# A change to a kernel

A Trainium2 kernel in raw Bass for eight cores. Each change is traced through the code before it is run; then its result is given, and at the end why.

## The inputs

From the reference program:

~~~python
kernel_name = 'mk_conv_preact_d2_conv_nchw8_758457'
_drawn_inputs = setup_inputs
def setup_inputs(seed: int = 0):
    np.random.seed(seed)
    _w = jnp.asarray
    def _rec_inputs():
        import jax
        import jax.numpy as jnp
        _gk = jax.random.key(seed)
        x = 1.508e-05 + 1 * jax.random.normal(jax.random.fold_in(_gk, 1), (8, 8, 1024, 1024), jnp.float32)
        return x
    x = _rec_inputs()
    def _L0_conv_setup():
        import jax, jax.numpy as jnp
        from jax import lax
        import numpy as np
        K = 13
        SIGMA = 6.0
        C = 8
        PAD = K // 2
        def _scipy_gaussian_kernel_2d(kernel_size: int, sigma: float) -> np.ndarray:
            radius = int(4.0 * sigma + 0.5)
            x = np.arange(-radius, radius + 1, dtype=np.float64)
            g1d = np.exp(-0.5 / (sigma * sigma) * x * x)
            g1d /= g1d.sum()
            delta = np.zeros(kernel_size, dtype=np.float64)
            delta[kernel_size // 2] = 1.0
            padded = np.pad(delta, radius, mode='symmetric')
            k1d = np.convolve(padded, g1d, mode='valid')
            k2d = np.outer(k1d, k1d)
            return k2d.astype(np.float32)
        key = jax.random.key(seed)
        x = jax.random.normal(key, (8, C, 1024, 1024), dtype=jnp.float32)
        k2d = _scipy_gaussian_kernel_2d(K, SIGMA)
        w = jnp.tile(jnp.asarray(k2d)[None, None], (C, 1, 1, 1))
        return {'x': x, 'w': w}
    _L0_conv_all = _L0_conv_setup()
    _L0_conv_in = {k: v for k, v in _L0_conv_all.items() if k in ('w', )}
    del _L0_conv_all
    def _L1_conv_setup():
        import jax, jax.numpy as jnp
        import numpy as np
        from jax import lax
        TEMPERATURE = 1.0
        def binarize(w, temperature=TEMPERATURE):
            replace = jnp.clip(w, -1.0, 1.0)
            mean = jnp.mean(jnp.abs(w), axis=(-1, -2, -3), keepdims=True)
            binary = jnp.sign(jnp.clip(w / max(temperature, 0.0), -1.0, 1.0))
            return (lax.stop_gradient(binary - replace) + replace) * mean
        key = jax.random.key(seed)
        k1, k2, k3 = jax.random.split(key, 3)
        x = jax.random.normal(k1, (16, 8, 1024, 1024), dtype=jnp.float32)
        weight = jax.random.normal(k2, (8, 8, 3, 3), dtype=jnp.float32)
        bias = jax.random.normal(k3, (8,), dtype=jnp.float32)
        return {'x': x, 'weight': weight, 'bias': bias}
    _L1_conv_all = _L1_conv_setup()
    _L1_conv_in = {k: v for k, v in _L1_conv_all.items() if k in ('weight', 'bias', )}
    del _L1_conv_all
    return {
        "x": x,
        "L0_conv_w": _L0_conv_in["w"],
        "L1_conv_weight": _L1_conv_in["weight"],
        "L1_conv_bias": _L1_conv_in["bias"],
    }
def setup_inputs(seed=0):
    import zlib
    import numpy as np
    out = dict(_drawn_inputs(seed))
    spreads = {}
    factors = {'L0_conv_w': 24.349}
    for name, (base, spread) in spreads.items():
        noise = np.random.default_rng([zlib.crc32(name.encode()), seed]).standard_normal(out[name].shape)
        drawn = base * np.exp(spread * noise) if base else spread * noise
        out[name] = jnp.asarray(drawn.astype(out[name].dtype))
    for name, factor in factors.items():
        out[name] = (out[name] * factor).astype(out[name].dtype)
    return out
~~~

## The kernel

This version passes the check below. Parts that the changes do not touch are left out, as marked.

~~~python
CORES, C, H, W = 8, 8, 1024, 1024
NCH = C
GROUP_CH = 2
NG = NCH // GROUP_CH
P = 128
K0, PAD0 = 13, 6
RB, CB = 16, 8
A_OUT, J_OUT = H // RB, W // CB
J_IN = J_OUT + 2
CH = CB // 2
P_HALF = RB * CH
SUB = 3
TRIPLES = A_OUT // SUB
A_IN = A_OUT + 1
PARTS = 4
SUM, ALT, BELOW, ABOVE = range(PARTS)
BLK_W = 3 * P
NB = 2 * BLK_W
TAP_SPLIT = (RB - PAD0) * CB
NW = PARTS * BLK_W
XCOLS = A_IN * J_IN
EDGE = (H * W - (A_IN - 2) * RB * (J_IN - 3) * CB) // P
P_T = 8
A_T = SUB * P_T
TILES = -(-TRIPLES // P_T)
CHUNKS = NCH * TILES
GROUP_CHUNKS = GROUP_CH * TILES
STEPS = PARTS * TILES
PIECES = 2 * TILES
PIECE_ROWS = [A_T // 2 * n for n in range(PIECES - 1)]
PIECE_ROWS += [(PIECE_ROWS[-1] + A_IN) // 2, A_IN]
PX = P_T * J_IN
PY = P_T * J_OUT
ROW_ORDER = (1, 2, 0)
NBN = 16
UNIT_STEPS = (1, 2, 3, 2) * 4
WEIGHT_STEP = (8, 5)
RING = 6
LEAD = PARTS
SIGNS_CHUNK = CHUNKS - GROUP_CHUNKS
GSCALE = 16.0
WSCALE = 1024.0
EPS = 1e-5
WIN, STEP = 16, 14
NWIN = (H - WIN) // STEP + 1
UNITS = -(-NWIN // 2)
UN = 8
FIRST_PIECES = ((slice(0, 1), slice(0, CB // 2)), (slice(0, 1), slice(CB // 2, CB)), (slice(1, 2), slice(0, CB)))
def build(nc, xb, edge, band, w0, centre, bias0, band1, band1_edge, w1, bias1, gmask, y1, y2):
    from contextlib import ExitStack
    import concourse.bass as bass
    from concourse import mybir
    F32, F16 = mybir.dt.float32, mybir.dt.float16
    ALU, ACT, AX = mybir.AluOpType, mybir.ActivationFunctionType, mybir.AxisListType
    RADD = bass.bass_isa.ReduceOp.add
    def after(engine, signal, count):
        if count > 0:
            engine.wait_ge(signal, count)
    with ExitStack() as ctx:
        def sb(name, shape, dt=F32):
            return ctx.enter_context(nc.sbuf_tensor(name, shape, dt))
        def sem(name):
            return ctx.enter_context(nc.semaphore(name))
        acc = ctx.enter_context(nc.psum_tensor("acc", [P, 8, 512], F32))
# ... lines 65 to 82 left out
            half_sum[:, 0:GROUP_CH * K0 * K0], yst[:, 0:(NCH - GROUP_CH) * K0 * K0])]
        xbn = sb("xbn", [P, (2 * NBN + 1) * 6])
        mv, wmax, bias_c = sb("mv", [P, 2]), sb("wmax", [P, C]), sb("bias_c", [P, NCH])
        pool_gate, dve_gate, act_gate = sb("pool_gate", [P, 4]), sb("dve_gate", [P, 1]), sb("act_gate", [P, 1])
        msum, vpart, vsum, dev, var, root, rroot, twice, rsig, sigma, total = [
            sb(n, [P, 1]) for n in ("msum", "vpart", "vsum", "dev", "var", "root", "rroot", "twice", "rsig", "sigma",
                                    "total")]
        mean, unmean, unmean2 = [sb(n, [P, NG]) for n in ("mean", "unmean", "unmean2")]
        gain = [sb(f"gain{s}", [P, 1]) for s in range(2)]
# ... lines 92 to 96 left out
        UC = 2 * W
        JP = J_OUT + 2
# ... lines 99 to 108 left out
        w1s = sb("w1s", [P, C * 9])
        wabs, oscale, bias_p = sb("wabs", [P, 1]), sb("oscale", [P, 1]), sb("bias_p", [P, 1])
        mask = sb("mask", [P, NG])
        part_sums, all_sums = sb("part_sums", [P, 2 * NCH]), sb("all_sums", [P, 2 * NCH])
        own, own_sums, moments = sb("own", [P, NCH]), sb("own_sums", [P, 2 * NCH]), sb("moments", [P, 2])
        sel = sb("sel", [P, NG])
        mean_x, mean_y, vr, rt, rrt, tw, rs, gain_y, shift_n = [
# ... lines 116 to 119 left out
        const_loaded, w0_first_loaded, w0_rest_loaded = [
            sem(n) for n in ("const_loaded", "w0_first_loaded", "w0_rest_loaded")]
        signs_loaded = sem("signs_loaded")
        gate_ready, act_gate_ready = sem("gate_ready"), sem("act_gate_ready")
        wmax_ready, dve_step = sem("wmax_ready"), sem("dve_step")
        part_mean_ready, mean_summed, mean_ready = sem("part_mean_ready"), sem("mean_summed"), sem("mean_ready")
        part_var_ready, var_summed = sem("part_var_ready"), sem("var_summed")
        var_ready, root_ready, gain_ready = sem("var_ready"), sem("root_ready"), sem("gain_ready")
        wgain_ready, centre_added, whi_ready, wlo_ready, weights_ready = (
            sem("wgain_ready"), sem("centre_added"), sem("whi_ready"), sem("wlo_ready"), sem("weights_ready"))
        mixed_ready, centred, last_centred, last_row_ready = (
            sem("mixed_ready"), sem("centred"), sem("last_centred"), sem("last_row_ready"))
        hi_ready, lo_ready = sem("hi_ready"), sem("lo_ready")
        side_ready = [sem(f"side_ready{r}") for r in range(RING)]
        part_done, half_sum_ready, half_alt_ready, shared_ready, rows_ready, squared = (
            sem("part_done"), sem("half_sum_ready"), sem("half_alt_ready"), sem("shared_ready"), sem("rows_ready"),
            sem("squared"))
        y_stored = [sem(f"y_stored{s}") for s in range(2)]
        yin_loaded = [sem(f"yin_loaded{s}") for s in range(UN)]
        signs_ready, sums_ready, sums_done = sem("signs_ready"), sem("sums_ready"), sem("sums_done")
# ... lines 140 to 146 left out
        def has_last_row(n):
            return n % TILES == TILES - 1
        def triples(n, part):
            q = min(P_T, TRIPLES - P_T * (n % TILES))
            return q + 1 if part in (BELOW, ABOVE) and has_last_row(n) else q
        def part_rows(t, q):
            return t.rearrange("p (a j) -> p a j", j=J_IN)[:, 0:q, :]
        def part_source(n, part):
            q = triples(n, part)
            if part in (SUM, ALT):
                return part_rows(mixed[:, part * PX:(part + 1) * PX], q)
            return x_rows(n, 1 if part == BELOW else 0, q)
        def x_rows(n, d, q):
            a = A_T * (n % TILES) + d
            return xv[n // TILES % 3][:, a:a + SUB * (q - 1) + 1:SUB, :]
        def y_rows(n, i, q):
            s = n % 2
            tile = yst[:, s * SUB * PY:(s + 1) * SUB * PY].rearrange("p (a j) -> p a j", j=J_OUT)
            return tile[:, i:i + SUB * (q - 1) + 1:SUB, :]
        def middle_rows(t, q):
            return t[:, 0:q * J_OUT].rearrange("p (a j) -> p a j", j=J_OUT)
        def sums(part, q):
            banks = acc[:, 2 * part:2 * part + 2, :].rearrange("p b (a j) -> p (b a) j", j=J_OUT)
            return banks[:, 0:q, :]
        def own_triples(n, i):
            return len(range(A_T * (n % TILES) + i, min(A_T * (n % TILES + 1), A_OUT), SUB))
        def piece_of(k, n):
            return piece_loaded[k % 3][n], 16 * (k // 3 + 1)
        def tile_stored(n):
            return y_stored[n % 2], 16 * (n // 2 + 1)
        def windows(u):
            return range(min(2, NWIN - 2 * u))
        def unit_added(u):
            return added[u % UN], u // UN + 1
        def unit_stored(u):
            twice = (u % 4 == 0) + (u == UNITS - 1)
            return stored[u % 4], 16 * (u // 4 + 1 + twice)
        block = ctx.enter_context(nc.Block())
        @block.sync
        def _(sp):
            def load_piece(k, n):
                cols = slice(PIECE_ROWS[n] * J_IN, PIECE_ROWS[n + 1] * J_IN)
                sp.dma_start(xs[k % 3][:, cols], xb[k, :, cols]).then_inc(piece_loaded[k % 3][n], 16)
            def load_w0(dst, k0, k1, loaded):
                sp.dma_start(dst, w0[k0:k1].partition_broadcast(P)).then_inc(loaded, 16)
            def load_band(k):
                after(sp, wlo_ready, k)
                sp.dma_start(bandf[:], band[k]).then_inc(band_loaded, 16)
            def load_edge(g):
                sp.dma_start(edges[g % 2], edge[g]).then_inc(edge_loaded[g % 2], 16)
            def stack_side(m):
                r = m % RING
                sp.wait_ge(hi_ready, m + 1)
                sp.dma_start(side[r][0:P_HALF], hi[r][0:P_HALF]).then_inc(side_ready[r], 16)
                sp.wait_ge(lo_ready, m + 1)
                sp.dma_start(side[r][P_HALF:P], lo[r][0:P_HALF]).then_inc(side_ready[r], 16)
            def store_tile(n):
                k, t = divmod(n, TILES)
                s, q = n % 2, RB * A_T * t
                a = min(A_T, A_OUT - A_T * t)
                tile = yst[:, s * SUB * PY:s * SUB * PY + a * J_OUT]
                sp.wait_ge(rows_ready, SUB * (n + 1))
                rows = y1[k:k + 1, q:q + RB * a, :].rearrange("k (a r) w -> (k r) a w", r=RB)
                rows = rows.rearrange("r a (c j) -> r c a j", c=CB)
                rows = rows.rearrange("r c a j -> (r c) a j")
                sp.dma_start(rows, tile.rearrange("p (a j) -> p a j", a=a)).then_inc(y_stored[s], 16)
            def load_unit(u):
                s = u % UN
                if u >= UN:
                    sp.wait_ge(*unit_added(u - UN))
                for w in windows(u):
                    q = STEP * (2 * u + w)
                    sp.dma_start(yin[s][:, w * W:(w + 1) * W],
                                 y1[:, q:q + WIN, :].rearrange("c q w -> q c w")).then_inc(yin_loaded[s], 16)
# ... lines 221 to 249 left out
            LEAD_U = 6
            FIRST_UNITS = [PARTS * CHUNKS - back for back in (6, 5, 3, 2)]
# ... lines 252 to 290 left out
        def _(pool):
            def mix(n, part):
                q = triples(n, ALT)
                one, two = {SUM: (1, 2), ALT: (2, 1), BELOW: (3, 1), ABOVE: (0, 2)}[part]
                if part == SUM:
                    k, t = divmod(n, TILES)
                    for i in range(2 * t, min(2 * t + 3, PIECES)):
                        pool.wait_ge(*piece_of(k, i))
                if part in (SUM, ALT):
                    after(pool, lo_ready, PARTS * (n - 1) + part + 1)
                else:
                    pool.wait_ge(mixed_ready, PARTS * n + part)
                nc.gpsimd.tensor_tensor(part_source(n, part)[:, 0:q, :], x_rows(n, one, q), x_rows(n, two, q),
                                        ALU.add if part == SUM else ALU.subtract).then_inc(mixed_ready, 1)
            def add_halves(n):
                q = triples(n, ALT)
                total = middle_rows(half_alt, q)
                pool.wait_ge(half_alt_ready, n + 1)
                nc.gpsimd.tensor_tensor(total, total, middle_rows(half_sum, q), ALU.add).then_inc(shared_ready, 1)
            def reduce_mean(g):
                pool.wait_ge(part_mean_ready, g + 1)
                nc.gpsimd.tensor_tensor(pool_gate[:, 0:1], pool_gate[:, 1:2], pool_gate[:, 2:3], ALU.add)
                nc.gpsimd.partition_all_reduce(msum[:], mv[:, 0:1], P, RADD).then_inc(mean_summed, 1)
            def reduce_var(g):
                pool.wait_ge(part_var_ready, g + 1)
                nc.gpsimd.tensor_tensor(pool_gate[:, 0:1], pool_gate[:, 1:2], pool_gate[:, 2:3], ALU.add)
                nc.gpsimd.partition_all_reduce(vsum[:], vpart[:], P, RADD).then_inc(var_summed, 1)
            nc.gpsimd.memset(pool_gate[:], 0.0).then_inc(gate_ready, 1)
            pool.wait_ge(gate_ready, 1)
            for n in range(CHUNKS):
                g, first = divmod(n, GROUP_CHUNKS)
                k, t = divmod(n, TILES)
                if first == 0 and g >= 1:
                    reduce_mean(g)
                mix(n, SUM)
                if n == 0:
                    mix(n, ALT)
                    reduce_mean(0)
                if first == 0:
                    reduce_var(g)
                    if n >= 2:
                        add_halves(n - 2)
                if n == 0:
                    mix(n, BELOW)
                if n >= 1:
                    mix(n, ALT)
                if n >= 1:
                    mix(n, BELOW)
                if n >= 2 and first:
                    add_halves(n - 2)
                mix(n, ABOVE)
            add_halves(CHUNKS - 2)
            add_halves(CHUNKS - 1)
            pool.wait_ge(sums_ready, 1)
            nc.gpsimd.partition_all_reduce(all_sums[:], part_sums[:], P, RADD).then_inc(sums_done, 1)
        @block.tensor
        def _(pe):
            for m in range(PARTS * CHUNKS):
                n, part = divmod(m, PARTS)
                k, r, q = n // TILES, m % RING, triples(n, part)
                if part == SUM:
                    after(pe, half_sum_ready, n)
                    pe.wait_ge(weights_ready, 4 * k + 1)
                elif part == ALT:
                    after(pe, half_alt_ready, n)
                    after(pe, rows_ready, SUB * (n - 1) + 1 if n >= 1 else 0)
                    pe.wait_ge(weights_ready, 4 * k + 4)
                elif n >= 1:
                    pe.wait_ge(rows_ready, SUB * (n - 1) + part)
                pe.wait_ge(lo_ready, m + 1)
                own = triples(n, ALT) if part == BELOW else q
                products = [(part, r, slice(a, min(a + 4, own))) for a in (0, 4)]
                if part == ABOVE and has_last_row(n):
                    products.append((BELOW, (m - 1) % RING, slice(q - 1, q)))
                for wt, srcs in ((whi, (hi, lo)), (wlo, (hi,))):
                    if part == SUM and wt is wlo:
                        pe.wait_ge(weights_ready, 4 * k + 3)
                    for j in range(2):
                        for src in srcs:
                            for of, ring, rows in products:
                                w = of * BLK_W + j * P
                                nc.tensor.matmul(sums(part, q)[:, rows, :], wt[k % 2][:, w:w + P],
                                                 part_rows(src[ring], q)[:, rows, j:j + J_OUT],
                                                 start=(j == 0 and wt is whi and src is hi and of == part), stop=False)
                pe.wait_ge(side_ready[r], 32 * (m // RING + 1))
                for wt in (whi, wlo):
                    for of, ring, rows in products[::-1]:
# ... lines 378 to 381 left out
                mm.then_inc(part_done, 1)
            pe.wait_ge(signs_ready, 1)
            pe.wait_ge(half_sum_ready, CHUNKS)
            pe.wait_ge(half_alt_ready, CHUNKS)
            pe.wait_ge(rows_ready, SUB * CHUNKS)
            def convolve(u, wins, halves=(0, 1), first_halves=False):
                for tap in (1, 0, 2):
                    wt = sign[:, tap * P:(tap + 1) * P]
                    if first_halves and tap != 1:
                        pe.wait_ge(first_split_ready, 1)
                    for win in wins:
                        for part in range(2):
                            src = u_parts[u % 4][:, win, part]
                            first, last = tap == 1 and part == 0, tap == 2 and part == 1
                            for half in halves:
                                if first_halves and tap == 1:
                                    pe.wait_ge((first_hi_ready, first_lo_ready)[part], half + 1)
                                out = acc[:, 4 * (u % 2) + 2 * win + half, :]
                                c0, c1 = 4 * half, 4 * half + 4
                                if tap == 0 and half == 0:
                                    nc.tensor.matmul(out[:, J_OUT:], wt, src[:, 0:3, 1:1 + J_OUT],
                                                     start=False, stop=False)
                                    mm = nc.tensor.matmul(out[:, 0:J_OUT], wt, src[:, CB - 1, 0:J_OUT],
                                                          start=False, stop=False)
                                elif tap == 2 and half == 1:
                                    nc.tensor.matmul(out[:, 0:3 * J_OUT], wt, src[:, 5:8, 1:1 + J_OUT],
                                                     start=False, stop=False)
                                    mm = nc.tensor.matmul(out[:, 3 * J_OUT:], wt, src[:, 0, 2:2 + J_OUT],
                                                          start=False, stop=last)
                                else:
                                    mm = nc.tensor.matmul(out, wt, src[:, c0 + tap - 1:c1 + tap - 1, 1:1 + J_OUT],
                                                          start=first, stop=last)
                return mm
            convolve(0, (0,), first_halves=True)
            pe.wait_ge(u_split_ready, 1)
            convolve(0, (1,)).then_inc(u_conv_done, 1)
            for u in range(1, UNITS):
                pe.wait_ge(u_split_ready, u + 1)
                if u >= 2:
                    pe.wait_ge(*unit_added(u - 2))
                if u + 1 < UNITS:
                    convolve(u, windows(u)).then_inc(u_conv_done, 1)
# ... lines 424 to 427 left out
        def _(act):
            def take_root(g):
                act.wait_ge(var_ready, g + 1)
                nc.scalar.activation(root[:], var[:], ACT.Sqrt).then_inc(root_ready, 1)
            def centre_sum(n):
                g = n // GROUP_CHUNKS
                act.wait_ge(mixed_ready, PARTS * n + SUM + 1)
                act.wait_ge(mean_ready, g + 1)
                src = part_source(n, SUM)
                nc.scalar.activation(src, src, ACT.Identity, bias=unmean2[:, g:g + 1]).then_inc(centred, 1)
            def centre_last_rows(n):
                k, g = n // TILES, n // GROUP_CHUNKS
                rows = xv[k % 3][:, A_IN - 2:A_IN, :]
                nc.scalar.activation(rows, rows, ACT.Identity, bias=unmean[:, g:g + 1]).then_inc(last_centred, 1)
                act.wait_ge(last_centred, k + 1)
# ... lines 443 to 455 left out
            def copy_half_sum(n):
                k, q = n // TILES, triples(n, SUM)
                act.wait_ge(part_done, PARTS * n + SUM + 1)
                if n >= 1:
                    act.wait_ge(shared_ready, n)
                    act.wait_ge(rows_ready, SUB * (n - 1) + 1)
                nc.scalar.activation(middle_rows(half_sum, q), sums(SUM, q), ACT.Identity, bias=level[:, k:k + 1],
                                     scale=half_scale[:, k:k + 1]).then_inc(half_sum_ready, 1)
            def copy_half_alt(n):
                k, q = n // TILES, triples(n, ALT)
                act.wait_ge(part_done, PARTS * n + ALT + 1)
                after(act, rows_ready, SUB * n)
                nc.scalar.activation(middle_rows(half_alt, q), sums(ALT, q), ACT.Identity,
                                     scale=half_scale[:, k:k + 1]).then_inc(half_alt_ready, 1)
            def finish_last_row(n):
                k, q = n // TILES, triples(n, ABOVE)
                act.wait_ge(part_done, PARTS * n + ABOVE + 1)
                act.wait_ge(rows_ready, SUB * n + 1)
                nc.scalar.activation(y_rows(n, 0, q)[:, q - 1, :], sums(ABOVE, q)[:, q - 1, :], ACT.Identity,
                                     bias=level[:, k:k + 1], scale=unscale[:, k:k + 1],
                                     accum_out=last_sum[:, k:k + 1]).then_inc(last_row_ready, 1)
            def square_rows(n, i):
                k, q, done = n // TILES, own_triples(n, i), SUB * n + ROW_ORDER.index(i)
                junk = square_buf[:, done % 2 * PY:done % 2 * PY + q * J_OUT].rearrange("p (a j) -> p a j", j=J_OUT)
                act.wait_ge(rows_ready, done + 1)
                after(act, squared, done - 1)
                nc.scalar.activation(junk, y_rows(n, i, q), ACT.Square, bias=unlevel[:, k:k + 1],
                                     accum_out=ysq[:, done:done + 1]).then_inc(squared, 1)
            def high_weights(k):
                act.wait_ge(wgain_ready, k + 1)
                act.wait_ge(centre_added, k + 1)
                after(act, part_done, STEPS * (k - 1))
                nc.scalar.activation(whi[k % 2][:, NB:], bandf[:], ACT.Identity,
                                     scale=wgain[k % 2][:]).then_inc(whi_ready, 1)
            act.wait_ge(act_gate_ready, 1)
            nc.scalar.activation(act_gate[:], act_gate[:], ACT.Sqrt)
            take_root(0)
# ... lines 493 to 497 left out
            for n in range(CHUNKS):
                k, t = divmod(n, TILES)
                g, tile = divmod(n, GROUP_CHUNKS)
                for part in range(PARTS):
# ... lines 502 to 517 left out
                        square_rows(n - 1, 1)
                        if has_last_row(n - 1):
                            finish_last_row(n - 1)
                    if part == ABOVE and tile == GROUP_CHUNKS - 2 and g + 1 < NG:
                        take_root(g + 1)
            square_rows(CHUNKS - 1, 1)
            square_rows(CHUNKS - 1, 2)
# ... lines 525 to 542 left out
            def first_high(u, ws, cs, ready):
                dst = u_parts[u][:, ws, 0, cs, 1:1 + J_OUT]
                src = yin[u].rearrange("p (w c j) -> p w c j", c=CB, j=J_OUT)[:, ws, cs]
                nc.scalar.activation(dst, src, ACT.Identity, bias=shift_n[:], scale=gain_y[:]).then_inc(ready, 1)
            def window_borders(u, w, lows, ready):
                dst = u_parts[u][:, w]
                act.wait_ge(first_lo_ready, lows)
                nc.scalar.activation(dst[:, :, CB - 1, 0:1], dst[:, :, 0, 1:2], ACT.Identity)
                nc.scalar.activation(dst[:, :, 0, J_OUT + 1:J_OUT + 2],
                                     dst[:, :, CB - 1, J_OUT:J_OUT + 1], ACT.Identity).then_inc(ready, 1)
            def borders(u):
                dst = u_parts[u % 4][:, 0:len(windows(u))]
                act.wait_ge(u_lo_ready, u)
                nc.scalar.activation(dst[:, :, :, CB - 1, 0:1], dst[:, :, :, 0, 1:2], ACT.Identity)
                nc.scalar.activation(dst[:, :, :, 0, J_OUT + 1:J_OUT + 2],
                                     dst[:, :, :, CB - 1, J_OUT:J_OUT + 1], ACT.Identity).then_inc(u_split_ready, 1)
# ... lines 559 to 573 left out
        def _(dve):
            steps = [0]
            def link(ins):
                steps[0] += 1
                ins.then_inc(dve_step, 1)
                dve.wait_ge(dve_step, steps[0])
            def x_stats(g, start, stop):
                for unit in range(start, stop):
                    c, n = divmod(unit, NBN)
                    k = GROUP_CH * g + c
                    a0, a1 = 1 + 4 * n, min(1 + 4 * (n + 1), A_IN - 1)
                    for i in range(PIECES):
                        if (a0 if n else 0) <= PIECE_ROWS[i] < a1:
                            dve.wait_ge(*piece_of(k, i))
                    last = nc.vector.bn_stats(xbn[:, unit * 6:(unit + 1) * 6], xv[k % 3][:, a0:a1, 1:J_IN - 2])
                    if unit == GROUP_CH * NBN - 1:
                        link(last)
            def edge_stats(g):
                dve.wait_ge(edge_loaded[g % 2], 16 * (g // 2 + 1))
                nc.vector.bn_stats(xbn[:, 2 * NBN * 6:], edges[g % 2])
            def x_mean_parts(g):
                nc.vector.memset(dve_gate[:], 0.0)
                nc.vector.bn_aggr(mv[:], xbn[:]).then_inc(part_mean_ready, 1)
            def x_var_parts(g):
                dve.wait_ge(mean_summed, g + 1)
                link(nc.vector.scalar_tensor_tensor(out=dev[:], in0=msum[:], scalar=1.0 / P, in1=mv[:, 0:1],
                                                    op0=ALU.mult, op1=ALU.subtract))
                nc.vector.scalar_tensor_tensor(out=vpart[:], in0=dev[:], scalar=dev[:], in1=mv[:, 1:2],
                                               op0=ALU.mult, op1=ALU.add).then_inc(part_var_ready, 1)
                nc.vector.tensor_scalar(unmean2[:, g:g + 1], msum[:], -2.0 / P, None, ALU.mult)
                nc.vector.tensor_scalar(unmean[:, g:g + 1], msum[:], -1.0 / P, None, ALU.mult)
                nc.vector.tensor_scalar(mean[:, g:g + 1], msum[:], 1.0 / P, None, ALU.mult).then_inc(mean_ready, 1)
                dve.wait_ge(mean_ready, g + 1)
            def x_gain(g):
                dve.wait_ge(var_summed, g + 1)
                nc.vector.tensor_scalar(var[:], vsum[:], 1.0 / P, EPS, ALU.mult, ALU.add).then_inc(var_ready, 1)
                dve.wait_ge(root_ready, g + 1)
                link(nc.vector.reciprocal(rroot[:], root[:]))
                link(nc.vector.scalar_tensor_tensor(out=twice[:], in0=var[:], scalar=rroot[:], in1=root[:],
                                                    op0=ALU.mult, op1=ALU.add))
                nc.vector.tensor_scalar(sigma[:], twice[:], 0.5, None, ALU.mult)
                link(nc.vector.reciprocal(rsig[:], twice[:]))
                nc.vector.tensor_scalar(gain[g % 2][:], rsig[:], 2.0 * GSCALE, None, ALU.mult).then_inc(gain_ready, 1)
                dve.wait_ge(gain_ready, g + 1)
            def largest_weight(src, k0, k1, loaded):
                dve.wait_ge(loaded, 16)
                nc.vector.tensor_reduce(wmax[:, k0:k1], src, AX.X, ALU.max,
                                        apply_absolute_value=True).then_inc(wmax_ready, 1)
            def weight_scale(k):
                g = k // GROUP_CH
                link(nc.vector.tensor_scalar(total[:], wmax[:, k:k + 1], sigma[:], 1.0 / WSCALE, ALU.add, ALU.mult))
                nc.vector.reciprocal(wgain[k % 2][:], total[:]).then_inc(wgain_ready, 1)
                nc.vector.tensor_tensor(level[:, k:k + 1], mean[:, g:g + 1], bias_c[:, k:k + 1], ALU.add)
                for scale, factor in ((unscale, 1.0), (half_scale, 0.5), (half_unscale, -0.5)):
                    nc.vector.tensor_scalar(scale[:, k:k + 1], total[:], factor / GSCALE, None, ALU.mult)
                nc.vector.scalar_tensor_tensor(out=unlevel[:, k:k + 1], in0=mean[:, g:g + 1], scalar=-1.0,
                                               in1=bias_c[:, k:k + 1], op0=ALU.mult, op1=ALU.subtract)
                dve.wait_ge(wgain_ready, k + 1)
            def add_centre(k):
                dve.wait_ge(band_loaded, 16 * (k + 1))
                bands = bandf[:].rearrange("p (t b o) -> p t b o", t=2, b=3)
                taps = ctr[:].rearrange("p (b o) -> p b o", b=2)
                for part, cols in ((ABOVE, slice(0, TAP_SPLIT)), (BELOW, slice(TAP_SPLIT, P))):
                    f = bands[:, part - BELOW, 0:2, cols]
                    last = nc.vector.scalar_tensor_tensor(out=f, in0=taps[:, :, cols], scalar=sigma[:], in1=f,
                                                          op0=ALU.mult, op1=ALU.add)
                last.then_inc(centre_added, 1)
            def low_weights(k):
                dve.wait_ge(whi_ready, k + 1)
                nc.vector.scalar_tensor_tensor(out=wlo[k % 2][:, NB:], in0=bandf[:], scalar=wgain[k % 2][:],
                                               in1=whi[k % 2][:, NB:], op0=ALU.mult,
                                               op1=ALU.subtract).then_inc(wlo_ready, 1)
            def mix_weights(k, wt, ready):
                dve.wait_ge(ready, k + 1)
                for part, op in ((SUM, ALU.add), (ALT, ALU.subtract)):
                    t0, t1, out = [wt[k % 2][:, i * BLK_W:(i + 1) * BLK_W] for i in (ABOVE, BELOW, part)]
                    nc.vector.tensor_tensor(out, t0, t1, op).then_inc(weights_ready, 1)
            def low_half(m):
                n, part = divmod(m, PARTS)
                g, q = n // GROUP_CHUNKS, triples(n, part)
                dve.wait_ge(hi_ready, m + 1)
                nc.vector.scalar_tensor_tensor(out=part_rows(lo[m % RING], q), in0=part_source(n, part),
                                               scalar=gain[g % 2][:], in1=part_rows(hi[m % RING], q), op0=ALU.mult,
                                               op1=ALU.subtract).then_inc(lo_ready, 1)
            def finish_rows(n, i, part, scale, rest):
                k, q, done = n // TILES, triples(n, ALT), SUB * n + ROW_ORDER.index(i)
                dve.wait_ge(part_done, PARTS * n + part + 1)
                nc.vector.scalar_tensor_tensor(out=y_rows(n, i, q), in0=sums(part, q), scalar=scale[:, k:k + 1],
                                               in1=middle_rows(rest, q), op0=ALU.mult, op1=ALU.add,
                                               accum_out=ysum[:, done:done + 1]).then_inc(rows_ready, 1)
            def finish_middle(n):
                dve.wait_ge(half_alt_ready, n + 1)
                if n >= 2:
                    dve.wait_ge(squared, SUB * (n - 1))
                    dve.wait_ge(*tile_stored(n - 2))
                finish_rows(n, 1, ALT, half_unscale, half_sum)
            def finish_outer(n, i, part):
                dve.wait_ge(shared_ready, n + 1)
                if part == ABOVE and has_last_row(n):
                    dve.wait_ge(last_row_ready, n // TILES + 1)
                finish_rows(n, i, part, unscale, half_alt)
            def prepare_signs():
                dve.wait_ge(signs_loaded, 16 * 5)
                for raw, plus in ((b1f, pos), (edge1[:], edge_pos[:])):
                    link(nc.vector.tensor_scalar(plus, raw, 0.0, None, ALU.is_gt))
                    link(nc.vector.tensor_scalar(raw, raw, 0.0, None, ALU.is_lt))
                nc.vector.tensor_tensor(edge_pos[:], edge_pos[:], edge1[:], ALU.subtract)
                link(nc.vector.tensor_tensor(sign[:], pos, b1f, ALU.subtract))
                rows = sign[:].rearrange("p (t r c) -> p t r c", t=3, r=WIN)[:, :, 0:WIN:WIN - 1, :]
                nc.vector.tensor_tensor(rows, rows, edge_pos[:].rearrange("p (t r c) -> p t r c", t=3, r=2), ALU.add)
                link(nc.vector.tensor_reduce(wabs[:], w1s[:], AX.X, ALU.add, apply_absolute_value=True))
                nc.vector.tensor_scalar(oscale[:], wabs[:], 1.0 / (C * 9 * GSCALE), None, ALU.mult).then_inc(signs_ready, 1)
            def own_group():
                for c in range(GROUP_CH):
                    nc.vector.tensor_scalar(own[:, c::GROUP_CH], mask[:], 1.0 / (GROUP_CH * H * W), None, ALU.mult)
                link(nc.vector.tensor_tensor(sel[:], mean[:], mask[:], ALU.mult))
                link(nc.vector.tensor_reduce(mean_x[:], sel[:], AX.X, ALU.add))
                link(nc.vector.tensor_tensor(mean_x[:], mean_x[:], bias_p[:], ALU.add))
            def tables():
                dve.wait_ge(rows_ready, SUB * CHUNKS)
                link(nc.vector.tensor_reduce(part_sums[:, 0:NCH], ysum[:].rearrange("p (k t) -> p k t", k=NCH), AX.X,
                                             ALU.add))
                link(nc.vector.tensor_tensor(part_sums[:, 0:NCH], part_sums[:, 0:NCH], last_sum[:], ALU.add))
                link(nc.vector.scalar_tensor_tensor(out=part_sums[:, 0:NCH], in0=unlevel[:], scalar=float(A_OUT * J_OUT),
                                                    in1=part_sums[:, 0:NCH], op0=ALU.mult, op1=ALU.add))
                dve.wait_ge(squared, SUB * CHUNKS)
                nc.vector.tensor_reduce(part_sums[:, NCH:], ysq[:].rearrange("p (k t) -> p k t", k=NCH), AX.X,
                                        ALU.add).then_inc(sums_ready, 1)
                dve.wait_ge(sums_done, 1)
                for half in range(2):
                    cols = slice(half * NCH, (half + 1) * NCH)
                    last = nc.vector.tensor_tensor(own_sums[:, cols], all_sums[:, cols], own[:], ALU.mult)
                link(last)
                link(nc.vector.tensor_reduce(moments[:], own_sums[:].rearrange("p (h c) -> p h c", h=2), AX.X, ALU.add))
                link(nc.vector.scalar_tensor_tensor(out=vr[:], in0=moments[:, 0:1], scalar=moments[:, 0:1],
                                                    in1=moments[:, 1:2], op0=ALU.mult, op1=ALU.subtract))
                nc.vector.tensor_scalar(vr[:], vr[:], 0.0, -EPS, ALU.min, ALU.add).then_inc(vr_ready, 1)
                nc.vector.tensor_scalar(mean_y[:], moments[:, 0:1], mean_x[:], None, ALU.add)
                dve.wait_ge(rt_ready, 1)
# ... lines 713 to 717 left out
                nc.vector.tensor_scalar(shift_n[:], mean_y[:], rs[:], 2.0 * GSCALE, ALU.mult,
                                        ALU.mult).then_inc(tables_ready, 1)
            def low_windows(u, ws, cs, ready):
                src = u_nrm[u % 2].rearrange("p (w c j) -> p w c j", w=2, c=CB)[:, ws, cs]
                dst = u_parts[u % 4]
                nc.vector.tensor_tensor(dst[:, ws, 1, cs, 1:1 + J_OUT], src, dst[:, ws, 0, cs, 1:1 + J_OUT],
                                        ALU.subtract).then_inc(ready, 1)
            def normalise_windows(u, ws):
                cols = slice(ws.start * W, ws.stop * W)
                link(nc.vector.tensor_scalar(u_nrm[u][:, cols], yin[u][:, cols], gain_y[:], shift_n[:],
                                             ALU.mult, ALU.add))
            def u_low_half(u):
                dve.wait_ge(u_hi_ready, u)
                low_windows(u, slice(0, len(windows(u))), slice(0, CB), u_lo_ready)
            def add_banks(u, b0, b1):
                cols = slice(b0 * W // 2, b1 * W // 2)
                bank = 4 * (u % 2)
                nc.vector.scalar_tensor_tensor(
                    out=yout[u % 4][:, cols], in0=acc[:, bank + b0:bank + b1, :].rearrange("p b e -> p (b e)"),
                    scalar=oscale[:], in1=yin[u % UN][:, cols], op0=ALU.mult, op1=ALU.add).then_inc(added[u % UN], 1)
            nc.vector.memset(act_gate[:], 1.0).then_inc(act_gate_ready, 1)
            x_stats(0, 0, NBN)
            edge_stats(0)
# ... lines 741 to 758 left out
            for n in range(CHUNKS):
                k, t = divmod(n, TILES)
                g, tile = divmod(n, GROUP_CHUNKS)
                for part in range(PARTS):
# ... lines 763 to 771 left out
                    if g + 1 < NG:
# ... lines 773 to 777 left out
                        if tile == GROUP_CHUNKS - 2:
                            if part == SUM:
                                x_mean_parts(g + 1)
                            if part == BELOW:
                                x_var_parts(g + 1)
                            if part == ABOVE:
                                x_gain(g + 1)
                    if k + 1 < NCH:
                        if m % STEPS == WEIGHT_STEP[(k + 1) % GROUP_CH]:
# ... lines 787 to 823 left out
def layouts(x, w0, w1, bias):
# ... lines 825 to 830 left out
    y0, y1, x0, x1 = PAD0, PAD0 + H, PAD0, PAD0 + W
# ... lines 832 to 834 left out
    half, r, c4, part, bj, ro, co = np.meshgrid(*[np.arange(n) for n in (2, RB, CH, 2, 3, RB, CB)], indexing="ij")
# ... lines 836 to 852 left out
    return {
        "xb": blocks.reshape(CORES, NCH, P, XCOLS), "edge": edge.reshape(CORES, NG, P, GROUP_CH * EDGE),
        "band": band, "w0": w0.reshape(C, K0 * K0), "centre": centre,
        "bias0": np.tile(bias, (P, 1)), "band1": band1.reshape(P, 3 * P), "band1_edge": band1_edge.reshape(P, 3 * 2 * C),
        "w1": np.tile(w1.reshape(C, C * 9), (WIN, 1)), "bias1": np.tile(bias.reshape(C, 1), (WIN, 1)),
        "gmask": gmask,
    }
def kernel(x, L0_conv_w, L1_conv_weight, L1_conv_bias):
# ... lines 861 to 868 left out
    for name, a in laid.items():
        for core in range(CORES):
            in_maps[core]["in_" + name] = np.ascontiguousarray(a[core] if name in split else a)
        one = in_maps[0]["in_" + name]
        args.append(nc.dram_tensor("in_" + name, one.shape, mybir.dt.from_np(one.dtype), kind="ExternalInput").ap())
    F32 = mybir.dt.float32
    y1 = nc.dram_tensor("y1", (C, H, W), F32, kind="Internal").ap()
    y2 = nc.dram_tensor("y2", (H, C, W), F32, kind="ExternalOutput").ap()
# ... lines 877 to 881 left out
~~~

## The check

Each version is built for the chip and then run in the instruction-level simulator with its race detector on. The run must end, and the outputs must be finite and agree with the reference within bounds. A version can fail by a data race, a semaphore race, a deadlock, NaN or inf, wrong values, a read of memory that it has not written, or a refusal by the build. The simulator fills memory that was never written with NaN and refuses most reads of bytes that still belong to an earlier tile.

## Change 1, to the kernel above

~~~diff
--- before.py
+++ after.py
@@ -48,11 +48,9 @@
 FIRST_PIECES = ((slice(0, 1), slice(0, CB // 2)), (slice(0, 1), slice(CB // 2, CB)), (slice(1, 2), slice(0, CB)))
 def build(nc, xb, edge, band, w0, centre, bias0, band1, band1_edge, w1, bias1, gmask, y1, y2):
     from contextlib import ExitStack
-    import concourse.bass as bass
     from concourse import mybir
     F32, F16 = mybir.dt.float32, mybir.dt.float16
     ALU, ACT, AX = mybir.AluOpType, mybir.ActivationFunctionType, mybir.AxisListType
-    RADD = bass.bass_isa.ReduceOp.add
     def after(engine, signal, count):
         if count > 0:
             engine.wait_ge(signal, count)
@@ -83,9 +81,10 @@
             half_sum[:, 0:GROUP_CH * K0 * K0], yst[:, 0:(NCH - GROUP_CH) * K0 * K0])]
         xbn = sb("xbn", [P, (2 * NBN + 1) * 6])
         mv, wmax, bias_c = sb("mv", [P, 2]), sb("wmax", [P, C]), sb("bias_c", [P, NCH])
-        pool_gate, dve_gate, act_gate = sb("pool_gate", [P, 4]), sb("dve_gate", [P, 1]), sb("act_gate", [P, 1])
-        msum, vpart, vsum, dev, var, root, rroot, twice, rsig, sigma, total = [
-            sb(n, [P, 1]) for n in ("msum", "vpart", "vsum", "dev", "var", "root", "rroot", "twice", "rsig", "sigma",
+        average = sb("average", [P, P])
+        act_gate = sb("act_gate", [P, 1])
+        vpart, dev, var, root, rroot, twice, rsig, sigma, total = [
+            sb(n, [P, 1]) for n in ("vpart", "dev", "var", "root", "rroot", "twice", "rsig", "sigma",
                                     "total")]
         mean, unmean, unmean2 = [sb(n, [P, NG]) for n in ("mean", "unmean", "unmean2")]
         gain = [sb(f"gain{s}", [P, 1]) for s in range(2)]
@@ -109,7 +108,7 @@
         w1s = sb("w1s", [P, C * 9])
         wabs, oscale, bias_p = sb("wabs", [P, 1]), sb("oscale", [P, 1]), sb("bias_p", [P, 1])
         mask = sb("mask", [P, NG])
-        part_sums, all_sums = sb("part_sums", [P, 2 * NCH]), sb("all_sums", [P, 2 * NCH])
+        part_sums = sb("part_sums", [P, 2 * NCH])
         own, own_sums, moments = sb("own", [P, NCH]), sb("own_sums", [P, 2 * NCH]), sb("moments", [P, 2])
         sel = sb("sel", [P, NG])
         mean_x, mean_y, vr, rt, rrt, tw, rs, gain_y, shift_n = [
@@ -120,7 +119,7 @@
         const_loaded, w0_first_loaded, w0_rest_loaded = [
             sem(n) for n in ("const_loaded", "w0_first_loaded", "w0_rest_loaded")]
         signs_loaded = sem("signs_loaded")
-        gate_ready, act_gate_ready = sem("gate_ready"), sem("act_gate_ready")
+        average_ready, act_gate_ready = sem("average_ready"), sem("act_gate_ready")
         wmax_ready, dve_step = sem("wmax_ready"), sem("dve_step")
         part_mean_ready, mean_summed, mean_ready = sem("part_mean_ready"), sem("mean_summed"), sem("mean_ready")
         part_var_ready, var_summed = sem("part_var_ready"), sem("var_summed")
@@ -168,6 +167,11 @@
         def sums(part, q):
             banks = acc[:, 2 * part:2 * part + 2, :].rearrange("p b (a j) -> p (b a) j", j=J_OUT)
             return banks[:, 0:q, :]
+        mean_of_all = acc[:, 2 * BELOW, 0:1]
+        var_of_all = acc[:, 2 * ABOVE, 0:1]
+        mean_sums = acc[:, 2 * ABOVE + 1, 0:2 * NCH]
+        def stats_chunk(n):
+            return n % GROUP_CHUNKS == GROUP_CHUNKS - 2 and n // GROUP_CHUNKS + 1 < NG
         def own_triples(n, i):
             return len(range(A_T * (n % TILES) + i, min(A_T * (n % TILES + 1), A_OUT), SUB))
         def piece_of(k, n):
@@ -307,47 +311,36 @@
                 total = middle_rows(half_alt, q)
                 pool.wait_ge(half_alt_ready, n + 1)
                 nc.gpsimd.tensor_tensor(total, total, middle_rows(half_sum, q), ALU.add).then_inc(shared_ready, 1)
-            def reduce_mean(g):
-                pool.wait_ge(part_mean_ready, g + 1)
-                nc.gpsimd.tensor_tensor(pool_gate[:, 0:1], pool_gate[:, 1:2], pool_gate[:, 2:3], ALU.add)
-                nc.gpsimd.partition_all_reduce(msum[:], mv[:, 0:1], P, RADD).then_inc(mean_summed, 1)
-            def reduce_var(g):
-                pool.wait_ge(part_var_ready, g + 1)
-                nc.gpsimd.tensor_tensor(pool_gate[:, 0:1], pool_gate[:, 1:2], pool_gate[:, 2:3], ALU.add)
-                nc.gpsimd.partition_all_reduce(vsum[:], vpart[:], P, RADD).then_inc(var_summed, 1)
-            nc.gpsimd.memset(pool_gate[:], 0.0).then_inc(gate_ready, 1)
-            pool.wait_ge(gate_ready, 1)
+            nc.gpsimd.memset(average[:], 1.0 / P).then_inc(average_ready, 1)
             for n in range(CHUNKS):
-                g, first = divmod(n, GROUP_CHUNKS)
-                k, t = divmod(n, TILES)
-                if first == 0 and g >= 1:
-                    reduce_mean(g)
                 mix(n, SUM)
-                if n == 0:
-                    mix(n, ALT)
-                    reduce_mean(0)
-                if first == 0:
-                    reduce_var(g)
-                    if n >= 2:
-                        add_halves(n - 2)
-                if n == 0:
-                    mix(n, BELOW)
-                if n >= 1:
-                    mix(n, ALT)
-                if n >= 1:
-                    mix(n, BELOW)
-                if n >= 2 and first:
+                mix(n, ALT)
+                mix(n, BELOW)
+                if n >= 2:
                     add_halves(n - 2)
                 mix(n, ABOVE)
             add_halves(CHUNKS - 2)
             add_halves(CHUNKS - 1)
-            pool.wait_ge(sums_ready, 1)
-            nc.gpsimd.partition_all_reduce(all_sums[:], part_sums[:], P, RADD).then_inc(sums_done, 1)
         @block.tensor
         def _(pe):
+            def average_means(g):
+                pe.wait_ge(part_mean_ready, g + 1)
+                nc.tensor.matmul(mean_of_all, average[:], mv[:, 0:1], start=True, stop=True).then_inc(mean_summed, 1)
+            def average_vars(g):
+                pe.wait_ge(part_var_ready, g + 1)
+                nc.tensor.matmul(var_of_all, average[:], vpart[:], start=True, stop=True).then_inc(var_summed, 1)
+            pe.wait_ge(average_ready, 1)
+            average_means(0)
+            average_vars(0)
             for m in range(PARTS * CHUNKS):
                 n, part = divmod(m, PARTS)
                 k, r, q = n // TILES, m % RING, triples(n, part)
+                if stats_chunk(n) and part == ALT:
+                    pe.wait_ge(rows_ready, SUB * (n - 1) + BELOW)
+                    average_means(n // GROUP_CHUNKS + 1)
+                if stats_chunk(n) and part == BELOW:
+                    pe.wait_ge(rows_ready, SUB * n)
+                    average_vars(n // GROUP_CHUNKS + 1)
                 if part == SUM:
                     after(pe, half_sum_ready, n)
                     pe.wait_ge(weights_ready, 4 * k + 1)
@@ -357,6 +350,10 @@
                     pe.wait_ge(weights_ready, 4 * k + 4)
                 elif n >= 1:
                     pe.wait_ge(rows_ready, SUB * (n - 1) + part)
+                if part == BELOW and (n == 0 or stats_chunk(n)):
+                    pe.wait_ge(mean_ready, (n + GROUP_CHUNKS - 1) // GROUP_CHUNKS + 1)
+                if part == ABOVE and (n == 0 or stats_chunk(n)):
+                    pe.wait_ge(var_ready, (n + GROUP_CHUNKS - 1) // GROUP_CHUNKS + 1)
                 pe.wait_ge(lo_ready, m + 1)
                 own = triples(n, ALT) if part == BELOW else q
                 products = [(part, r, slice(a, min(a + 4, own))) for a in (0, 4)]
@@ -384,6 +381,8 @@
             pe.wait_ge(half_sum_ready, CHUNKS)
             pe.wait_ge(half_alt_ready, CHUNKS)
             pe.wait_ge(rows_ready, SUB * CHUNKS)
+            pe.wait_ge(sums_ready, 1)
+            nc.tensor.matmul(mean_sums, average[:], part_sums[:], start=True, stop=True).then_inc(sums_done, 1)
             def convolve(u, wins, halves=(0, 1), first_halves=False):
                 for tap in (1, 0, 2):
                     wt = sign[:, tap * P:(tap + 1) * P]
@@ -518,7 +517,7 @@
                         square_rows(n - 1, 1)
                         if has_last_row(n - 1):
                             finish_last_row(n - 1)
-                    if part == ABOVE and tile == GROUP_CHUNKS - 2 and g + 1 < NG:
+                    if part == ALT and tile == GROUP_CHUNKS - 2 and g + 1 < NG:
                         take_root(g + 1)
             square_rows(CHUNKS - 1, 1)
             square_rows(CHUNKS - 1, 2)
@@ -592,21 +591,19 @@
                 dve.wait_ge(edge_loaded[g % 2], 16 * (g // 2 + 1))
                 nc.vector.bn_stats(xbn[:, 2 * NBN * 6:], edges[g % 2])
             def x_mean_parts(g):
-                nc.vector.memset(dve_gate[:], 0.0)
                 nc.vector.bn_aggr(mv[:], xbn[:]).then_inc(part_mean_ready, 1)
             def x_var_parts(g):
                 dve.wait_ge(mean_summed, g + 1)
-                link(nc.vector.scalar_tensor_tensor(out=dev[:], in0=msum[:], scalar=1.0 / P, in1=mv[:, 0:1],
-                                                    op0=ALU.mult, op1=ALU.subtract))
+                link(nc.vector.tensor_tensor(dev[:], mean_of_all, mv[:, 0:1], ALU.subtract))
                 nc.vector.scalar_tensor_tensor(out=vpart[:], in0=dev[:], scalar=dev[:], in1=mv[:, 1:2],
                                                op0=ALU.mult, op1=ALU.add).then_inc(part_var_ready, 1)
-                nc.vector.tensor_scalar(unmean2[:, g:g + 1], msum[:], -2.0 / P, None, ALU.mult)
-                nc.vector.tensor_scalar(unmean[:, g:g + 1], msum[:], -1.0 / P, None, ALU.mult)
-                nc.vector.tensor_scalar(mean[:, g:g + 1], msum[:], 1.0 / P, None, ALU.mult).then_inc(mean_ready, 1)
+                nc.vector.tensor_scalar(unmean2[:, g:g + 1], mean_of_all, -2.0, None, ALU.mult)
+                nc.vector.tensor_scalar(unmean[:, g:g + 1], mean_of_all, -1.0, None, ALU.mult)
+                nc.vector.tensor_scalar(mean[:, g:g + 1], mean_of_all, 1.0, None, ALU.mult).then_inc(mean_ready, 1)
                 dve.wait_ge(mean_ready, g + 1)
             def x_gain(g):
                 dve.wait_ge(var_summed, g + 1)
-                nc.vector.tensor_scalar(var[:], vsum[:], 1.0 / P, EPS, ALU.mult, ALU.add).then_inc(var_ready, 1)
+                nc.vector.tensor_scalar(var[:], var_of_all, 1.0, EPS, ALU.mult, ALU.add).then_inc(var_ready, 1)
                 dve.wait_ge(root_ready, g + 1)
                 link(nc.vector.reciprocal(rroot[:], root[:]))
                 link(nc.vector.scalar_tensor_tensor(out=twice[:], in0=var[:], scalar=rroot[:], in1=root[:],
@@ -685,7 +682,7 @@
                 nc.vector.tensor_scalar(oscale[:], wabs[:], 1.0 / (C * 9 * GSCALE), None, ALU.mult).then_inc(signs_ready, 1)
             def own_group():
                 for c in range(GROUP_CH):
-                    nc.vector.tensor_scalar(own[:, c::GROUP_CH], mask[:], 1.0 / (GROUP_CH * H * W), None, ALU.mult)
+                    nc.vector.tensor_scalar(own[:, c::GROUP_CH], mask[:], float(P) / (GROUP_CH * H * W), None, ALU.mult)
                 link(nc.vector.tensor_tensor(sel[:], mean[:], mask[:], ALU.mult))
                 link(nc.vector.tensor_reduce(mean_x[:], sel[:], AX.X, ALU.add))
                 link(nc.vector.tensor_tensor(mean_x[:], mean_x[:], bias_p[:], ALU.add))
@@ -702,7 +699,7 @@
                 dve.wait_ge(sums_done, 1)
                 for half in range(2):
                     cols = slice(half * NCH, (half + 1) * NCH)
-                    last = nc.vector.tensor_tensor(own_sums[:, cols], all_sums[:, cols], own[:], ALU.mult)
+                    last = nc.vector.tensor_tensor(own_sums[:, cols], mean_sums[:, cols], own[:], ALU.mult)
                 link(last)
                 link(nc.vector.tensor_reduce(moments[:], own_sums[:].rearrange("p (h c) -> p h c", h=2), AX.X, ALU.add))
                 link(nc.vector.scalar_tensor_tensor(out=vr[:], in0=moments[:, 0:1], scalar=moments[:, 0:1],
@@ -778,9 +775,9 @@
                         if tile == GROUP_CHUNKS - 2:
                             if part == SUM:
                                 x_mean_parts(g + 1)
+                            if part == ALT:
+                                x_var_parts(g + 1)
                             if part == BELOW:
-                                x_var_parts(g + 1)
-                            if part == ABOVE:
                                 x_gain(g + 1)
                     if k + 1 < NCH:
                         if m % STEPS == WEIGHT_STEP[(k + 1) % GROUP_CH]:
~~~

### Trace

1. The hunks in order.
   - Imports: `bass` and `RADD` go.
   - Buffers: `average` [128,128] fp32 is new; `pool_gate`, `dve_gate`, `msum`, `vsum` and `all_sums` go. `gate_ready` becomes `average_ready`.
   - PSUM names: `mean_of_all` (bank 4, column 0), `var_of_all` (bank 6, column 0), `mean_sums` (bank 7, columns 0 to 15), and the helper `stats_chunk`.
   - GpSimd: `reduce_mean`, `reduce_var` and the final all-reduce go. The mix order is now SUM, ALT, BELOW, `add_halves(n - 2)`, ABOVE for every chunk.
   - TensorE: `average_means` and `average_vars`, at the start and in stats chunks; new waits on `mean_ready` and `var_ready`; a final matmul into `mean_sums`.
   - ScalarE: `take_root(g + 1)` moves from ABOVE to ALT.
   - VectorE: the statistics read PSUM; the gate memset goes; `own` is scaled by `P`; `x_var_parts` and `x_gain` move one part earlier.

2. Constants. A_OUT = 64, TRIPLES = 21, TILES = 3, CHUNKS = 24, GROUP_CHUNKS = 6, NG = 4, LEAD = 4. Stats chunks are n = 4, 10 and 16. `sums` gives SUM banks 0-1, ALT 2-3, BELOW 4-5, ABOVE 6-7.

3. Scaling. The old code summed over partitions and multiplied by 1/P. The new code multiplies by a matrix of 1/128, which is exact in fp32, then by 1. `own` changes from 1/(2HW) to 128/(2HW), matching a mean in place of a sum. The numbers agree.

4. Operands. The matmuls read fp32 SBUF and write at most 16 fp32 columns inside one bank. `tensor_tensor(dev[:], mean_of_all, mv[:, 0:1], ...)` and the `own_sums` product each have one PSUM input, so they respect the limit of one that the Trainium skill states on its PSUM page. GpSimd writes only SBUF in `average`, and `pe.wait_ge(average_ready, 1)` orders that memset before its first read.

5. Do the new bank writes collide with readers?
   - At n = 4, ALT, TensorE waits `rows_ready` >= 3*3+2 = 11, so BELOW of chunk 3 has left bank 4 before `average_means(1)`.
   - At BELOW it waits 12, so ABOVE of chunk 3 has left bank 6.
   - Before its own products, BELOW waits `mean_ready` >= (4+5)//6+1 = 2, and ABOVE waits `var_ready` >= 2. At n = 0 both counts are 1; at n = 16 they are 4.
   - The last read of `mean_of_all` carries the `mean_ready` increment, and the `var_of_all` read carries `var_ready`. These bank accesses are ordered.
   - `mean_sums` in bank 7 is next written by the convolution of u = 1, whose inputs depend on `tables_ready`, after the `own_sums` read. That closes too.

6. Which waits went away with the removed GpSimd blocks? `reduce_mean(0)` held `pool.wait_ge(part_mean_ready, 1)`, and `reduce_var(0)` held a wait on `part_var_ready`. In the old n = 0 trip the order was `mix(0, SUM)`, `mix(0, ALT)`, `reduce_mean(0)`, `reduce_var(0)`, then `mix(0, BELOW)` and `mix(0, ABOVE)`. The question is whether those waits also protected some memory from the later mixes.

7. Destinations of the mixes. SUM and ALT write `mixed`. For BELOW and ABOVE, `part_source` returns `x_rows(n, 1)` and `x_rows(n, 0)`, which are slices of `xv[n // TILES % 3]`. At n = 0, `mix(0, BELOW)` writes rows 1, 4, ..., 22 of `xv[0]` in place with row 3 minus row 1, and so on. `mix(0, ABOVE)` writes rows 0, 3, ..., 21.

8. Who else reads those rows raw? VectorE's `x_stats(0, 0, NBN)` takes k = 0 and calls `nc.vector.bn_stats(..., xv[k % 3][:, a0:a1, 1:J_IN - 2])`. Unit 0 reads rows 1 to 4, unit 1 rows 5 to 8, up to unit 5 with rows 21 to 24. These overlap the rows in step 7, in the same columns and partitions. The group mean needs the raw input.

9. Does any wait in the new GpSimd stream order `mix(0, BELOW)` after those reads?
   - `mix(0, SUM)` waits for `piece_of(0, 0..2)`, the loads, which VectorE also waits for. Its `after(pool, lo_ready, 4*(0-1)+0+1)` has count -3, so no wait is issued.
   - `mix(0, ALT)` has count -2: none.
   - `mix(0, BELOW)` waits `mixed_ready` >= 2 and `mix(0, ABOVE)` waits `mixed_ready` >= 3, both raised by GpSimd's own mixes.
   - The memset of `average` waits for nothing.

   No VectorE increment appears anywhere on the path. In the other direction, nothing printed makes `bn_stats` wait for the mixes, and such an order would be wrong anyway because the mix destroys the raw rows. The printed GpSimd body is complete, so the left-out VectorE lines cannot add a wait to it.

10. Is the overlap real in time? Once the first three pieces land, GpSimd does two short mixes and then overwrites rows 1 to 22, while VectorE starts its 16 channel-0 units on those pieces. The engines run independently; the Trainium skill's architecture page says that only semaphores synchronise them. The pair is an unordered read and write of SBUF whichever engine arrives first.

11. Do later chunks have the same hole?
   - `mix(1, ALT)` waits `lo_ready` >= 2. `low_half(0)` uses `gain[0]`, made after the group 0 statistics, so chunk 1 onward in group 0 is closed.
   - For n = 6, `mix(6, ALT)` waits `lo_ready` >= 22. With a lead of 4, `low_half(21)` falls at VectorE step 17, after `x_mean_parts(1)` at step 16. The exact lead call is in left-out lines, but this place is not needed for the finding.

12. The move of `take_root` to ALT while `x_gain` sits at BELOW could stall if ScalarE's high halves for that step come after it. Those loop lines are left out, so nothing is claimed. The gate memset before `bn_aggr` carried no semaphore; the order of `edge_stats` against `bn_aggr` is also partly in left-out lines. Counting the tensors' own sizes alone, the net growth is about 420 bytes per partition, and the total cannot be formed.

13. Weighing. The arithmetic, bank ordering and operand rules close. The lost order between `bn_stats` on channel 0 and the in-place `mix(0, BELOW)` and `mix(0, ABOVE)` is present on every schedule and is met at the first chunk, before any stats chunk. It could also spoil the mean and variance, but the race detector should report first. The forecast is a data race on the `xs` buffer of channel 0.

Verdict before the run: it fails with a data race (chance of passing: 4 in 100).

### Result

The version failed with a data race.

~~~text
RaceCondition: Single-core race (core 0)
WRITE(x0) without proper synchronization with prior op READ(x0) which is DVE instruction #2, but this WRITE is only synchronized with DVE instructions through #0.
Prior Instruction I-5566 : DVE BNStats wait:S[piece_loaded0_0]>=16 out=[dt.float32@xbn_set:[[198, 128], [1, 6]]] in=[dt.float32@x0_set+131:[[8450, 128], [130, 4], [1, 127]]] 
Current Instruction I-760 :  PL TensorTensor wait:S[mixed_ready]>=2 out=[dt.float32@x0_set+130:[[8450, 128], [390, 8], [1, 130]]] in=[dt.float32@x0_set+390:[[8450, 128], [390, 8], [1, 130]], dt.float32@x0_set+130:[[8450, 128], [390, 8], [1, 130]]] op=AluOpType.subtract  update:S[mixed_ready]++1
~~~

## Trying a fix

Step 9 found it: `x0` is `xs[0]`, the write is `mix(0, BELOW)` behind `mixed_ready` >= 2, and the read is the unit 0 `bn_stats`. A repair can supply the lost `part_mean_ready` wait. Placed before `mix(n, BELOW)`, it covers every group's first chunk.

~~~diff
--- before.py
+++ after.py
@@ -316,4 +316,6 @@
                 mix(n, SUM)
                 mix(n, ALT)
+                if n % GROUP_CHUNKS == 0:
+                    pool.wait_ge(part_mean_ready, n // GROUP_CHUNKS + 1)
                 mix(n, BELOW)
                 if n >= 2:
~~~

The `bn_aggr` that raises `part_mean_ready` follows the group's `bn_stats` on VectorE, so both in-place mixes come after the raw reads. The counts 1 to 4 equal those of the removed `reduce_mean`, whose wait at n = 0 stood at this same place, so no new cycle is expected. What remains are the left-out ScalarE and VectorE lines: the earlier `take_root` may stall, and `bn_aggr` lost its gate. Passing is the likelier outcome. Chance of passing: 82 in 100.

The patched version deadlocked.

~~~text
DeadlockException: Deadlock detected!
simulate(): machine quiescent with 16 timeline(s) still parked — deadlock:
  Core 0: ACT waits for DVE, DVE waits for ACT.
  Core 0: ACT is stuck at I-4502 (Activation, kernel.py:432): var_ready (Sem134) is 1 an
~~~

### A second try, on top of the first

The race is gone, and a deadlock that it hid now shows; the first patch fell short of step 12's open point. The cut message leaves ScalarE in a `take_root` with `var_ready` at 1, so `take_root(1)` wants 2, at n = 4, ALT (m = 17). VectorE gives that count in `x_gain(1)` at BELOW (m = 18). With LEAD = 4, VectorE likely runs `low_half(22)` before it, which waits `hi_ready` >= 23. ScalarE likely raises that in its own step 18, behind the blocked root. Both calls sat at ABOVE before the change, which moved the root two parts and the gain one. A repair can put the root after step 18's high half: `take_root` goes to BELOW, level with `x_gain`. This also covers n = 10 and 16.

~~~diff
--- before.py
+++ after.py
@@ -520,5 +520,5 @@
                         if has_last_row(n - 1):
                             finish_last_row(n - 1)
-                    if part == ALT and tile == GROUP_CHUNKS - 2 and g + 1 < NG:
+                    if part == BELOW and tile == GROUP_CHUNKS - 2 and g + 1 < NG:
                         take_root(g + 1)
             square_rows(CHUNKS - 1, 1)
~~~

ScalarE then finishes its step 18 work before it waits for `var_ready`, and VectorE can reach `x_gain(1)`, as both did at ABOVE before the change. The count of roots stays 4. The risk is `average_vars(1)`, which needs `rows_ready` >= 12: if the ABOVE rows of chunk 3 finish only after VectorE's step 18, a second deadlock follows. Left-out lines decide that, but the one-part shift looks consistent. Chance of passing: 77 in 100.

The patched version passed the check.

The passing run confirms both patches together, and the earlier deadlock shows that the Pool wait alone was not enough. The race is cured by a real order and the deadlock by moving a wait later on ScalarE, though the patched version was not run on a chip. The try guessed that `low_half(22)` precedes `x_gain(1)`; those lines are left out and the pass does not prove it. The patch gives up ScalarE's root at ALT. For n = 6, 12 and 18 the Pool wait may be more order than needed.

## Why change 1 failed

The rule for the race is on the Trainium skill's architecture page: the engines run independently and only a semaphore orders their accesses to the same memory. In the first kernel `reduce_mean(0)` stood between `mix(0, ALT)` and `mix(0, BELOW)`, and its `pool.wait_ge(part_mean_ready, g + 1)` protected the raw rows. The change deleted that wait together with the reduction.

The rule for the deadlock is that an in-order engine must not wait for a count whose producer first needs something that the waiting engine issues later. Before the change `take_root` and `x_gain` sat in the same part of the step, so ScalarE had likely issued that step's high half before it asked for the variance. That the high half is what VectorE lacked rests on left-out lines, but the pass after moving `take_root` alone bears out that its place was the fault.

A chip could be harmed by the race: `bn_stats` could read differences in place of input and give a wrong mean and variance (not run).

The trace in hindsight. Steps 6 to 9 decided the first fault, and they hold: the deleted wait, the in-place destination, the raw reader and the counts -3 and -2.

Step 10 is false where it says that GpSimd "overwrites rows 1 to 22". BELOW writes rows 1, 4, ..., 22 and ABOVE rows 0, 3, ..., 21, as step 7 has it; rows 2, 5, ..., 20 stay untouched. The overlap remains.

Step 11's second item rests on left-out lines for the lead, and no run settles n = 6 without the new wait. Step 12 rightly suspected that `take_root` at ALT could stall, but claimed nothing. The run with only the Pool wait added stopped there, and the patched version, with `take_root` at BELOW, passed. Step 13's forecast of the race was right, but the race hid this second fault.

To carry over. When a cross-engine reduction moves to another engine, list the waits in each deleted block and check which later reads and writes on the old engine they were holding back, here GpSimd mixes over rows that VectorE still reads. When two ends of a handshake move to earlier parts of a loop, check that the waiting engine still issues first what the other needs to reach its end.
